# A change to a kernel

A Trainium2 kernel in raw Bass. Each change is traced through the code before it is run; then its result is given, and at the end why.

## The inputs

From the reference program:

~~~python
kernel_name = 'mk_gnn_preln_d1_gnn_r8_ce48a6'
_drawn_inputs = setup_inputs
def setup_inputs(seed: int=0):
    np.random.seed(seed)
    _w = jnp.asarray
    def _rec_inputs():
        import jax
        import jax.numpy as jnp
        _gk = jax.random.key(seed)
        x = -0.000202 + 1 * jax.random.normal(jax.random.fold_in(_gk, 1), (12500, 128), jnp.float32)
        src = jax.random.randint(jax.random.fold_in(_gk, 2), (400000,), 0, 12500, jnp.int32)
        dst = jax.random.randint(jax.random.fold_in(_gk, 3), (400000,), 0, 12500, jnp.int32)
        _o = jnp.argsort(dst, stable=True)
        src = src[_o]
        dst = dst[_o]
        edge_attr_32 = 0.000196303 + 1.00016 * jax.random.normal(jax.random.fold_in(_gk, 11), (400000, 32), jnp.float32)
        return (x, src, dst, edge_attr_32)
    x, src, dst, edge_attr_32 = _rec_inputs()
    def _L0_gnn_setup():
        import jax, jax.numpy as jnp
        import numpy as np
        N, E = (6250, 100000)
        ND, ED, OD = (128, 32, 128)
        key = jax.random.key(seed)
        ks = jax.random.split(key, 12)
        inp = {'x': jax.random.normal(ks[0], (N, ND), dtype=jnp.float32), 'ei': jax.random.randint(ks[1], (2, E), 0, N, dtype=jnp.int64), 'ea': jax.random.normal(ks[2], (E, ED), dtype=jnp.float32), 'w1': jax.random.normal(ks[3], (2 * ND + ED, OD), dtype=jnp.float32) / np.sqrt(2 * ND + ED), 'b1': jnp.zeros((OD,), dtype=jnp.float32), 'w2': jax.random.normal(ks[4], (OD, OD), dtype=jnp.float32) / np.sqrt(OD), 'b2': jnp.zeros((OD,), dtype=jnp.float32), 'w_ih': jax.random.normal(ks[5], (OD, 3 * ND), dtype=jnp.float32) / np.sqrt(OD), 'b_ih': jnp.zeros((3 * ND,), dtype=jnp.float32), 'w_hh': jax.random.normal(ks[6], (ND, 3 * ND), dtype=jnp.float32) / np.sqrt(ND), 'b_hh': jnp.zeros((3 * ND,), dtype=jnp.float32)}
        return inp
    _L0_gnn_all = _L0_gnn_setup()
    _L0_gnn_in = {k: v for k, v in _L0_gnn_all.items() if k in ('w1', 'b1', 'w2', 'b2', 'w_ih', 'b_ih', 'w_hh', 'b_hh')}
    del _L0_gnn_all
    return {'x': x, 'src': src, 'dst': dst, 'edge_attr_32': edge_attr_32, 'L0_gnn_w1': _L0_gnn_in['w1'], 'L0_gnn_b1': _L0_gnn_in['b1'], 'L0_gnn_w2': _L0_gnn_in['w2'], 'L0_gnn_b2': _L0_gnn_in['b2'], 'L0_gnn_w_ih': _L0_gnn_in['w_ih'], 'L0_gnn_b_ih': _L0_gnn_in['b_ih'], 'L0_gnn_w_hh': _L0_gnn_in['w_hh'], 'L0_gnn_b_hh': _L0_gnn_in['b_hh']}
def setup_inputs(seed=0):
    import zlib
    import numpy as np
    out = dict(_drawn_inputs(seed))
    spreads = {'L0_gnn_b1': (0.0, 0.1),
     'L0_gnn_b2': (0.0, 0.1),
     'L0_gnn_b_ih': (0.0, 0.766),
     'L0_gnn_b_hh': (0.0, 0.8)}
    factors = {}
    for name, (base, spread) in spreads.items():
        noise = np.random.default_rng([zlib.crc32(name.encode()), seed]).standard_normal(out[name].shape)
        drawn = base * np.exp(spread * noise) if base else spread * noise
        out[name] = jnp.asarray(drawn.astype(out[name].dtype))
    for name, factor in factors.items():
        out[name] = (out[name] * factor).astype(out[name].dtype)
    return out
~~~

## The kernel

This version passes the check below. Parts that the changes do not touch are left out, as marked.

~~~python
from contextlib import ExitStack
import concourse.bass as bass
from concourse import mybir
ALU = mybir.AluOpType
ACT = mybir.ActivationFunctionType
AX = mybir.AxisListType
F32 = mybir.dt.float32
I32 = mybir.dt.int32
P = 128
EPS = 1e-05
N = 12500
NT = -(-N // P)
# ... lines 13 to 21 stand in the diff
E = 400000
T = 5
G = 5
# ... lines 25 to 30 stand in the diff
WB = P - ED
W = WB - 1
BMAX = N - W
FN = N // CHUNKS
assert FN * CHUNKS == N
LAG = 2
LN = LAG * FN
SETS = ((0, 1, 2), (3, 4))
NSETS = len(SETS)
SET_OF = {s: k for k, members in enumerate(SETS) for s in members}
STARTS = {members[0]: k for k, members in enumerate(SETS)}
ENDS = {members[-1]: k for k, members in enumerate(SETS)}
ONEHOT_PLACE = (0, 1, 2, 0, 1)
# ... lines 44 to 53 stand in the diff
GATES = 3 * D
ROW = D + 4
def gather_tiles(s):
    return T - 1 if s == PICKED else T
def gnn_kernel(nc, x, src_cols, dst_cols, dst_rows, src_tiles, dst_tiles, ea_t, w1, b1, w2, b2, w_ih, b_ih, w_hh, b_hh, out):
    p_rows = nc.dram_tensor("p_rows", [NPAD, D], F32, kind="Internal").ap()
    base_f_dram = nc.dram_tensor("base_f_dram", [CHUNKS, NSETS], F32, kind="Internal").ap()
    base_i_dram = nc.dram_tensor("base_i_dram", [CHUNKS, NSETS], I32, kind="Internal").ap()
    q_rows = nc.dram_tensor("q_rows", [NPAD, D], F32, kind="Internal").ap()
    sum_rows = nc.dram_tensor("sum_rows", [NPAD, ROW], F32, kind="Internal").ap()
    with ExitStack() as ctx:
        def sb(name, shape, dt=F32):
            return ctx.enter_context(nc.sbuf_tensor(name, shape, dt))
        def sem(name):
            return ctx.enter_context(nc.semaphore(name))
        def sems(name, n):
            return [sem(f"{name}{i}") for i in range(n)]
        acc = sb("acc", [P, NPAD])
        xt = acc[:, :].rearrange("p (n f) -> p n f", f=D)
        hT = sb("hT", [P, NPAD])
        low = sb("low", [P, NPAD])
        deg = low[0:1, :]
        SW = NB * D
        stage = [low[:, k * SW:(k + 1) * SW].rearrange("p (n f) -> p n f", f=D) for k in range(2)]
        at = 2 * SW
        dst_nat = low[0:CHUNKS, at:at + G * GE].bitcast(I32)
        at += G * GE
        w1_src = low[:, at:at + D]
        at += D
        w2_sb = low[:, at:at + D]
        at += D
        w2T = low[:, at:at + D]
        at += D
        wih_sb = low[:, at:at + GATES]
# ... lines 88 to 100 stand in the diff
        onehot = sb("onehot", [P, 1 + max(ONEHOT_PLACE), T, WB])
        base_bc = sb("base_bc", [P, CHUNKS * NSETS])
        lhs = sb("lhs", [P, G, T, PGAP])
        dst_row = sb("dst_row", [WB, G, GE], I32)
        node_at = sb("node_at", [P, CHUNKS * NSETS])
# ... lines 106 to 108 left out
        w1_dst = sb("w1_dst", [P, D])
        w1_keep = sb("w1_keep", [P, D])
        picked = sb("picked", [P, P])
        idx = sb("idx", [P, G, T], I32)
        count = sb("count", [WB, G])
        set_count = sb("set_count", [WB, NSETS])
        ident = sb("ident", [P, P])
        iota_w = sb("iota_w", [P, W])
# ... lines 117 to 120 left out
        bih_col = sb("bih_col", [P, 3])
        bhh_col = sb("bhh_col", [P, 3])
        brz_col = sb("brz_col", [P, 2])
        eps_col = sb("eps_col", [P, 1])
        stats = sb("stats", [P, 2, NB, 6])
        mv = sb("mv", [P, 2, NB, 2])
# ... lines 127 to 133 stand in the diff
        base_f = sb("base_f", [P, NSETS])
        base_n = sb("base_n", [P, NSETS], I32)
        viol = sb("viol", [P, 4])
        floor_c = sb("floor_c", [P, 1])
        flag_f = sb("flag_f", [1, 1])
        flag_i = sb("flag_i", [1, 1], I32)
# ... lines 140 to 158 left out
        ps = ctx.enter_context(nc.psum_tensor("ps", [P, 4096], F32))
# ... lines 160 to 164 left out
        gate_ps1 = ps[0:1, 3584:3584 + P]
        q_ps = ps[0:W, 0:D]
        iota_ps = ps[:, 512:512 + W]
        last_ps = [ps[:, b * 512:b * 512 + LN] for b in (0, 1, 2, 4)]
        last_back = ps[0:FN, 3584:3584 + LAG * D].rearrange("p (k f) -> p k f", k=LAG)
# ... lines 170 to 176 stand in the diff
        base_stored, base_bc_in, base_i_in, eps_set, dve_chain = (sem(n) for n in ("base_stored", "base_bc_in", "base_i_in", "eps_set", "dve_chain"))
        w2T_ready, w2T_copied, w2ih_ready, w2ih_copied = (sem(n) for n in ("w2T_ready", "w2T_copied", "w2ih_ready", "w2ih_copied"))
        pad_zeroed, x_tail_in = sem("pad_zeroed"), sem("x_tail_in")
# ... lines 180 to 187 stand in the diff
        idx_in, ea_in, dst_row_in, rows_in = (sems(n, G) for n in ("idx_in", "ea_in", "dst_row_in", "rows_in"))
        onehot_ready, lhs_ready, pre_ready = (sems(n, G) for n in ("onehot_ready", "lhs_ready", "pre_ready"))
        summed, message_ready, seg_ready = (sems(n, G) for n in ("summed", "message_ready", "seg_ready"))
        h_win_ready, q_ready, rhs_ready, acc_added, counted = (sems(n, NSETS) for n in (
            "h_win_ready", "q_ready", "rhs_ready", "acc_added", "counted"))
# ... lines 193 to 203 stand in the diff
        block = ctx.enter_context(nc.Block())
        def wait(eng, s, value):
            if not (isinstance(value, int) and value <= 0):
                eng.wait_ge(s, value)
# ... lines 208 to 212 left out
        def exists(group):
            return group is not None and not (isinstance(group[0], int) and group[0] >= CHUNKS)
# ... lines 215 to 219 left out
        def over_chunks(eng, body, first=0):
# ... lines 221 to 240 left out
        def _(sp):
            def load_x(k, par):
                xv = x[0:(NT - 1) * P, :].rearrange("(n p) f -> p n f", p=P)
                sp.dma_start(xt[:, bass.ds(k * NB, NB), :], xv[:, bass.ds(k * NB, NB), :]).then_inc(x_in[par], 16)
            pv = p_rows.rearrange("(n p) f -> p n f", p=P)
            def store(i, par):
                sp.wait_ge(p_copied[par], i + 1)
                sp.dma_start(pv[:, bass.ds((i * 2 + par) * NB, NB), :], stage[par]).then_inc(p_stored[par], 16)
# ... lines 249 to 251 left out
            load_x(0, 0)
            load_x(1, 1)
            sp.dma_start(w1_src, w1[0:D, :]).then_inc(w1_in, 16)
# ... lines 255 to 260 stand in the diff
            with sp.Fori(0, turns - 1) as i:
                for par in range(2):
                    load_next(i + LOADS_AHEAD, par)
                    store(i, par)
            i = turns - 1
            load_next(i + LOADS_AHEAD, 0)
            store(i, 0)
            k = BATCHES - 1
            sp.wait_ge(x_in[1], k // 2 * 16)
# ... lines 270 to 302 stand in the diff
            def load_group(c, s):
                wait(sp, lhs_ready[s], c)
                sp.dma_start(dst_row[:, s, :], dst_rows[bass.ds(c, 1), s * GE:(s + 1) * GE].to_broadcast([WB, GE])).then_inc(dst_row_in[s], 16)
                wait(sp, pre_ready[s], c)
                sp.dma_start(lhs[WB:P, s, :, 0:P],
                             ea_t[:, bass.ds(c * (G * GE) + s * GE, GE)].rearrange("f (t p) -> f t p", t=T)).then_inc(ea_in[s], 16)
            def chunk(c):
                for s in range(G):
                    ahead = after(c, s, AHEAD)
                    if exists(ahead):
# ... lines 313 to 335 stand in the diff
                    sp.wait_ge(rows_in[s], 16 * gather_tiles(s))
                sp.dma_start(g_b1, b1.unsqueeze(0)).then_inc(g_b1_in, 16)
                with sp.Fori(0, NT) as j:
                    sp.wait_ge(g_q_copied, j + 1)
                    sp.dma_start(q_rows[bass.ds(j * P, P), :], g_q).then_inc(g_q_stored, 16)
                with sp.Fori(0, TILES) as t:
                    sp.wait_ge(g_scattered, t * 16 + 16)
                    sp.dma_start(g_src, src_tiles[bass.ds(t, 1), :].rearrange("o p -> p o")).then_inc(g_src_in, 16)
                    sp.dma_start(g_dst, dst_tiles[bass.ds(t, 1), :].rearrange("o p -> p o")).then_inc(g_dst_in, 16)
                    sp.dma_start(lhs[WB:P, 0, 0, 0:P], ea_t[:, bass.ds(t * P, P)]).then_inc(g_ea_in, 16)
                sp.wait_ge(g_scattered, TILES * 16 + 16)
                def load_sums(j):
                    wait(sp, g_sumsT_ready, j)
                    sp.dma_start(g_sum, sum_rows[bass.ds(j * P, P), :]).then_inc(g_sums_in, 16)
                load_sums(0)
                with sp.Fori(1, NT) as j:
                    load_sums(j)
            choose(sp, fast, general)
        @block.gpsimd
# ... lines 355 to 361 stand in the diff
            pool.wait_ge(ident_zeroed, 1)
            nc.gpsimd.affine_select(out=ident[:], in_=ident[:], compare_op=ALU.not_equal, fill=1.0, base=0,
                                    pattern=[[-1, P]], channel_multiplier=1).then_inc(consts_ready, 1)
            def normalise(i, par, first):
                pool.wait_ge(shift_ready[par], i + 1)
                if not first:
                    pool.wait_ge(xT_ready[par], i)
                k = ACT_FROM - POOL_FROM
                xr = acc[:, bass.ds((i * 2 + par) * (NB * D) + POOL_FROM * D, k * D)].rearrange("p (n f) -> p n f", f=D)
                y = xn[par][:, POOL_FROM * D:ACT_FROM * D].rearrange("p (n f) -> p n f", f=D)
                scale, offset = (v[:, par, POOL_FROM:ACT_FROM].unsqueeze(2).to_broadcast([P, k, D]) for v in (rstd, shift))
                nc.gpsimd.tensor_tensor(y, xr, scale, ALU.mult).then_inc(scaled[par], 1)
                pool.wait_ge(scaled[par], i + 1)
                nc.gpsimd.tensor_tensor(y, y, offset, ALU.add).then_inc(xn_pool_ready[par], 1)
# ... lines 376 to 380 left out
            for par in range(2):
                pool.wait_ge(p_stored[par], BATCHES // 2 * 16)
# ... lines 383 to 427 left out
        def _(act):
            act.dma_start(b2_col[:], b2.unsqueeze(1)).then_inc(bias_in, 16)
            act.dma_start(bih_col[:], b_ih).then_inc(bias_in, 16)
            act.dma_start(bhh_col[:], b_hh).then_inc(bias_in, 16)
# ... lines 432 to 436 left out
            def normalise(i, par, first):
                act.wait_ge(shift_ready[par], i + 1)
                if not first:
                    act.wait_ge(xT_ready[par], i)
                for t in range(ACT_FROM, NB):
                    last = nc.scalar.activation(xn[par][:, t * D:(t + 1) * D],
# ... lines 443 to 453 stand in the diff
                if not first:
                    act.wait_ge(p_stored[par], i * 16)
                nc.scalar.copy(stage[par].rearrange("p n f -> p (n f)"), p_ps[par]).then_inc(p_copied[par], 1)
# ... lines 457 to 502 stand in the diff
            def copy_window(c, k):
                b = nc.values_load(base_i[0:1, bass.ds(c * NSETS + k, 1)], (mybir.EngineType.Activation,), min_val=0, max_val=BMAX,
                                   skip_runtime_bounds_check_because=BASE_IN_RANGE)
                old = set_before(c, k)
                if old:
                    act.wait_ge(q_ready[old[1]], old[0] + 1)
                nc.scalar.copy(h_win[:], hT[:, bass.ds(b, W)]).then_inc(h_win_ready[k], 1)
            def copy_q(c, k):
# ... lines 511 to 526 stand in the diff
                act.wait_ge(summed[s], c + 1)
                m = rows[:, s, 0:gather_tiles(s), :]
                nc.scalar.activation(m, m, ACT.Relu).then_inc(message_ready[s], 1)
                if s == PICKED:
                    nc.scalar.activation(rows[:, s, T - 1, :], pre_ps[s % 2][:, (T - 1) * D:GE], ACT.Relu).then_inc(message_ready[s], 1)
            def load_x_fin(n):
                wait(act, out_ready, n)
                act.dma_start(x_fin[:], x[bass.ds(n * FN, FN), :]).then_inc(x_fin_in, 16)
            def gate_activations(n):
                act.wait_ge(gates_ready, n + 1)
                wait(act, upd_ready, n)
                for g in range(2):
                    last = nc.scalar.activation(rz[:, g, :], gate_ps[:, g, :], ACT.Sigmoid, bias=brz_col[:, g:g + 1])
                last.then_inc(rz_ready, 1)
            def candidate(n):
                act.wait_ge(n_pre_ready, n + 1)
                nc.scalar.activation(cand[:], cand[:], ACT.Tanh, bias=bih_col[:, 2:3]).then_inc(cand_ready, 1)
            def store(n):
                act.wait_ge(out_ready, n + 1)
                act.dma_start(out[bass.ds(n * FN, FN), :], out_fin[:]).then_inc(stored, 16)
            def step(c, s):
# ... lines 548 to 551 left out
                if starting[1] in STARTS and exists(starting):
                    copy_window(starting[0], STARTS[starting[1]])
                if s == 0 and ending is not None:
                    load_x_fin(ending)
# ... lines 556 to 564 stand in the diff
                if s == 4 and ending is not None:
                    store(ending)
            def chunk(c):
# ... lines 568 to 574 left out
            def finish_last():
                n = CHUNKS - LAG
                act.wait_ge(seg_ready[1], CHUNKS)
                act.dma_start(last_x, x[N - LN:N, :].rearrange("(k p) f -> p k f", p=FN)).then_inc(x_fin_in, 16)
                for g in range(2):
                    act.wait_ge(gates_ready, n + 1 + g)
                    nc.scalar.activation(last_rz[:, g, :], last_ps[g], ACT.Sigmoid, bias=brz_col[:, g:g + 1]).then_inc(rz_ready, 1)
# ... lines 582 to 597 left out
            def general():
# ... lines 599 to 609 left out
                with act.Fori(0, TILES) as t:
                    act.wait_ge(g_summed, t + 1)
                    nc.scalar.activation(g_p, g_p, ACT.Relu).then_inc(g_message_ready, 1)
                with act.Fori(0, NT) as j:
                    act.wait_ge(g_sumsT_ready, j + 1)
                    nc.scalar.copy(acc[:, bass.ds(j * P, P)], seg_ps[:, 0:P])
                    nc.scalar.copy(deg[0:1, bass.ds(j * P, P)], gate_ps1[0:1, 0:P]).then_inc(g_sumsT_kept, 1)
# ... lines 617 to 620 left out
        def _(dve):
            chain = [0]
            def link(ins):
                chain[0] += 1
# ... lines 625 to 630 stand in the diff
                if not first:
                    dve.reg_add(turn_reg, i, 1)
                    turn = turn_reg
                dve.wait_ge(x_in[par], i * 16 + 16)
                for t in range(NB):
                    last = nc.vector.bn_stats(stats[:, par, t, :], acc[:, bass.ds((i * 2 + par) * (NB * D) + t * D, D)])
                last.then_inc(stats_done[par], 1)
                dve.wait_ge(eps_set, 1)
                dve.wait_ge(stats_done[par], turn)
                for t in range(NB):
                    last = nc.vector.bn_aggr(mv[:, par, t, :], stats[:, par, t, :])
                last.then_inc(aggr_done[par], 1)
            def scales(i, par, first):
                if not first:
                    dve.wait_ge(xn_pool_ready[par], i)
# ... lines 646 to 650 left out
            def normalise(i, par, first):
                if not first:
                    dve.wait_ge(xT_ready[par], i)
                for t in range(POOL_FROM):
                    last = nc.vector.tensor_scalar(xn[par][:, t * D:(t + 1) * D],
# ... lines 656 to 673 left out
            i = BATCHES // 2 - 1
            dve.wait_ge(x_tail_in, 16)
            statistics(i, 1, False)
# ... lines 677 to 683 stand in the diff
                last = nc.vector.tensor_reduce(gmax[0:CHUNKS, k:k + 1], dn, AX.X, ALU.max)
            link(last)
            link(nc.vector.tensor_scalar(base_f[0:CHUNKS, :], gmin[0:CHUNKS, :], float(BMAX), None, ALU.min))
            nc.vector.tensor_copy(base_n[0:CHUNKS, :], base_f[0:CHUNKS, :]).then_inc(ranges_ready, 1)
            link(nc.vector.tensor_tensor(gmax[0:CHUNKS, :], gmax[0:CHUNKS, :], base_f[0:CHUNKS, :], ALU.subtract))
            nc.vector.tensor_reduce(viol[0:CHUNKS, 0:1], gmax[0:CHUNKS, :], AX.X, ALU.max)
            link(nc.vector.tensor_reduce(viol[0:CHUNKS, 1:2], gmin[0:CHUNKS, :], AX.X, ALU.min))
            nc.vector.tensor_scalar(viol[0:CHUNKS, 0:1], viol[0:CHUNKS, 0:1], float(W - 1), None, ALU.subtract)
# ... lines 692 to 708 stand in the diff
                dve.wait_ge(dst_in, c * 16 + 16)
                wait(dve, onehot_ready[G - 1], c)
                for k, members in enumerate(SETS):
                    tiles = slice(members[0] * T, (members[-1] + 1) * T)
                    last = nc.vector.tensor_scalar(dst_rel[:, tiles], dst_int[:, tiles], base_bc[:, bass.ds(c * NSETS + k, 1)], None,
                                                   ALU.subtract)
                last.then_inc(dst_rel_ready, 1)
            def build_onehot(c, s):
# ... lines 717 to 720 left out
                nc.vector.tensor_tensor(onehot[:, ONEHOT_PLACE[s], :, 0:W],
                                        dst_rel[:, s * T:(s + 1) * T].unsqueeze(2).to_broadcast([P, T, W]),
                                        iota_ps.unsqueeze(1).to_broadcast([P, T, W]), ALU.is_equal).then_inc(onehot_ready[s], 1)
            def build_lhs(c, s):
                dve.wait_ge(dst_row_in[s], c * 16 + 16)
                wait(dve, pre_ready[s], c)
                wait(dve, counted[SET_OF[s]], c)
# ... lines 728 to 730 left out
            def sum_counts(c, k):
                members = SETS[k]
                for s in members:
# ... lines 734 to 749 stand in the diff
                k = gather_tiles(s)
                dve.wait_ge(pre_ready[s], c + 1)
                dve.wait_ge(rows_in[s], c * (16 * k) + 16 * k)
                r = rows[:, s, 0:k, :].rearrange("p t f -> p (t f)")
                nc.vector.tensor_tensor(r, r, pre_ps[s % 2][:, 0:k * D], ALU.add).then_inc(summed[s], 1)
            def add_segments(c, k):
# ... lines 756 to 762 left out
                nc.vector.tensor_tensor(acc[:, bass.ds(b, W)], acc[:, bass.ds(b, W)], sg[:, 0:W], ALU.add).then_inc(acc_added[k], 1)
                nc.vector.tensor_tensor(deg[0:1, bass.ds(b, W)], deg[0:1, bass.ds(b, W)], sg[0:1, W:2 * W],
                                        ALU.add).then_inc(acc_added[k], 1)
# ... lines 766 to 771 left out
            def update(n):
# ... lines 773 to 778 left out
                nc.vector.tensor_tensor(upd[:], upd[:], cand[:], ALU.add).then_inc(upd_ready, 1)
            def residual(n):
                dve.wait_ge(back_ready, n + 1)
                dve.wait_ge(x_fin_in, n * 16 + 16)
                wait(dve, stored, n * 16)
                nc.vector.tensor_tensor(out_fin[:], x_fin[:], back_ps, ALU.add).then_inc(out_ready, 1)
            def step(c, s):
                n, ending = finishing(c)
                done = before(c, s, AHEAD + 1)
                if done and done[1] in ENDS:
                    if isinstance(c, int) and c == 1:
# ... lines 790 to 795 stand in the diff
                    build_lhs(c, s)
                    if s in ENDS:
                        sum_counts(c, ENDS[s])
                if s != 1 and old:
# ... lines 800 to 806 stand in the diff
                if s == 1 and ending is not None:
                    candidate_pre(ending)
# ... lines 809 to 819 left out
            def finish_last():
                n = CHUNKS - LAG
                dve.wait_ge(rz_ready, n + 1)
                nc.vector.scalar_tensor_tensor(out=last_upd, in0=last_ps[3], scalar=bhh_col[:, 2:3], in1=last_rz[:, 0, :],
                                               op0=ALU.add, op1=ALU.mult).then_inc(fin_chain, 1)
# ... lines 825 to 850 left out
            def general():
# ... lines 852 to 854 left out
                with dve.Fori(0, TILES) as t:
# ... lines 856 to 863 left out
                    nc.vector.tensor_copy(g_bc, g_dstf.to_broadcast([P, P])).then_inc(g_bc_ready, 1)
# ... lines 865 to 875 left out
                    then(nc.vector.tensor_tensor(g_p, g_p, pre_ps[0][:, 0:D], ALU.add))
                    assert step[0] == steps
                    nc.vector.tensor_tensor(g_p, g_p, g_q, ALU.add).then_inc(g_summed, 1)
                    nc.vector.tensor_tensor(g_new[:, D:D + 1], g_sum[:, D:D + 1], g_count, ALU.add)
# ... lines 880 to 888 stand in the diff
            pe.wait_ge(consts_ready, 1)
            pe.wait_ge(w1_in, 16)
            def transpose_rows(i, par, first):
                pe.wait_ge(xn_dve_ready[par], i + 1)
                pe.wait_ge(xn_pool_ready[par], i + 1)
                pe.wait_ge(xn_act_ready[par], i + 1)
                if not first:
                    pe.wait_ge(hT_kept[par], i)
                for t in range(NB):
# ... lines 898 to 908 stand in the diff
            transpose_rows(0, 1, True)
# ... lines 910 to 916 stand in the diff
                products(i, 1, False)
            i = BATCHES // 2 - 1
            transpose_rows(i, 1, False)
            products(i, 0, False)
            products(i, 1, False)
# ... lines 922 to 927 stand in the diff
            nc.tensor.matmul(setup_ps[:, 0:GATES], w2T, wih_sb, start=True, stop=True).then_inc(w2ih_ready, 1)
            pe.wait_ge(w2ih_copied, 1)
# ... lines 930 to 937 stand in the diff
                    pe.wait_ge(rhs_ready[old[1]], old[0] + 1)
                pe.wait_ge(h_win_ready[k], c + 1)
                nc.tensor.matmul(q_ps, h_win[:], w1_dst[:], start=True, stop=True).then_inc(q_ready[k], 1)
            def pre_activation(c, s):
                old = before(c, s, {0: 1, 1: 3}.get(s, 2))
                if old and old[1] == PICKED:
                    pe.wait_ge(message_ready[PICKED], old[0] * 2 + 2)
# ... lines 945 to 950 left out
                for t in range(T):
                    gathered = t < gather_tiles(s)
# ... lines 953 to 960 stand in the diff
                k = SET_OF[s]
                pe.wait_ge(onehot_ready[s], c + 1)
                pe.wait_ge(message_ready[s], c * 2 + 2 if s == PICKED else c + 1)
# ... lines 964 to 966 left out
                first, last = s in STARTS, s in ENDS
# ... lines 968 to 974 left out
            def gates(n):
                if not (isinstance(n, int) and n == 0):
                    wait(pe, out_ready, n)
                a, d, h = (v[:, bass.ds(n * FN, FN)] for v in (acc, deg, hT))
                for g in range(3):
                    cols = slice(g * D, (g + 1) * D)
                    nc.tensor.matmul(gate_ps[:, g, :], w2ih[:, cols], a, start=True, stop=False)
                    last = nc.tensor.matmul(gate_ps[:, g, :], b2ih[0:1, cols], d, start=False, stop=(g == 2))
# ... lines 983 to 1011 left out
            def fast():
# ... lines 1013 to 1030 left out
                for g in (2, 0, 1):
                    cols = slice(g * D, (g + 1) * D)
                    nc.tensor.matmul(last_ps[g], w2ih[:, cols], a, start=(g == 2), stop=False)
                    last = nc.tensor.matmul(last_ps[g], b2ih[0:1, cols], d, start=False, stop=True)
# ... lines 1035 to 1039 left out
                for k in range(LAG):
                    last = nc.tensor.transpose(last_back[:, k, :], last_upd[:, k * FN:(k + 1) * FN], ident[:])
# ... lines 1042 to 1088 left out
        "src_tiles": _np.ascontiguousarray(src.reshape(TILES, P)),
# ... lines 1090 to 1104 left out
~~~

## The check

Each version is built for the chip and then run in the instruction-level simulator with its race detector on. The run must end, and the outputs must be finite and agree with the reference within bounds. A version can fail by a data race, a semaphore race, a deadlock, NaN or inf, wrong values, a read of memory that it has not written, or a refusal by the build. The simulator fills memory that was never written with NaN and refuses most reads of bytes that still belong to an earlier tile.

## Change 1, to the kernel above

~~~diff
--- before.py
+++ after.py
@@ -13,9 +13,8 @@
 NPAD = NT * P
 NB = 7
 LOADS_AHEAD = 4
-N_ZERO_DVE = N // 3
-POOL_FROM = 2
-ACT_FROM = 6
+POOL_FROM = 1
+ACT_FROM = 5
 BATCHES = NT // NB
 TAIL = N - (NT - 1) * P
 assert BATCHES % 2 == 0 and BATCHES * NB == NT
@@ -25,6 +24,7 @@
 GE = T * P
 GROUPS = E // GE
 CHUNKS = GROUPS // G
+EVEN = CHUNKS // 16 * 16
 TILES = GROUPS * T
 assert CHUNKS * G * GE == E
 ED = 32
@@ -44,10 +44,10 @@
 AHEAD = 3
 PGAP = P + 4
 PICKED = 3
-PICKS_DVE = (8, 8, 8, 8, 0)
-PICKS_ACT = (24, 24, 24, 24, 0)
-N_DVE, N_ACT = sum(PICKS_DVE), sum(PICKS_ACT)
-assert N_DVE + N_ACT == P
+PICKS_DVE = ((0, 8), (32, 8), (64, 8), (96, 8))
+PICKS_ACT = ((8, 24), (40, 24), (72, 24), (104, 24))
+TURN_PICKS = tuple((d[0], d[1] + a[1]) for d, a in zip(PICKS_DVE, PICKS_ACT))
+assert sorted(e for first, n in PICKS_DVE + PICKS_ACT for e in range(first, first + n)) == list(range(P))
 IN_RANGE = "src holds node indices, 0 to N - 1"
 BASE_IN_RANGE = "the window's base is a least node index, and a minimum holds it at BMAX"
 D = 128
@@ -88,13 +88,11 @@
         at += GATES
         xn = [low[:, at + k * NB * D:at + (k + 1) * NB * D] for k in range(2)]
         at += 2 * NB * D
-        hT_batch = [low[:, at + k * NB * D:at + (k + 1) * NB * D] for k in range(2)]
-        at += 2 * NB * D
         base_i = low[ED:ED + 1, at:at + CHUNKS * NSETS].bitcast(I32)
         at += CHUNKS * NSETS
         assert at <= NPAD
-        pick_dve = low[2 * ED:2 * ED + 1, 0:CHUNKS * N_DVE].bitcast(I32)
-        pick_act = low[3 * ED:3 * ED + 1, 0:CHUNKS * N_ACT].bitcast(I32)
+        picks = low[2 * ED:2 * ED + 1, NPAD - P:NPAD].bitcast(I32)
+        assert at <= NPAD - P
         dst_int = sb("dst_int", [P, G * T], I32)
         dst_rel = sb("dst_rel", [P, G * T])
         rows = sb("rows", [P, G, T, D])
@@ -127,7 +125,6 @@
         std = sb("std", [P, 2, NB])
         rstd = sb("rstd", [P, 2, NB])
         table_load = sb("table_load", [P, 1])
-        zero_col = sb("zero_col", [P, 1])
         shift = sb("shift", [P, 2, NB])
         gmin = sb("gmin", [P, NSETS])
         gmax = sb("gmax", [P, NSETS])
@@ -170,7 +167,7 @@
         xT_ps = [ps[:, k * 1024:k * 1024 + NB * D] for k in range(2)]
         p_ps = [ps[:, 2048 + k * 1024:2048 + k * 1024 + NB * D] for k in range(2)]
         setup_ps = ps[:, 0:512]
-        violT_ps = ps[0:1, 4096 - P:4096 - P + CHUNKS]
+        violT_ps = ps[0:1, 1536:1536 + CHUNKS]
         w1_in, weights_in, bias_in, dst_in, dstn_in = (sem(n) for n in ("w1_in", "weights_in", "bias_in", "dst_in", "dstn_in"))
         ident_zeroed, consts_ready, ranges_ready, viol_ready, violT_ready, flag_ready = (sem(n) for n in (
             "ident_zeroed", "consts_ready", "ranges_ready", "viol_ready", "violT_ready", "flag_ready"))
@@ -180,8 +177,8 @@
         x_in = sems("x_in", 2)
         stats_done, aggr_done, std_ready, rstd_done, shift_ready = (sems(n, 2) for n in (
             "stats_done", "aggr_done", "std_ready", "rstd_done", "shift_ready"))
-        scaled, xn_dve_ready, xn_pool_ready, xn_act_ready, xT_ready, hT_ready, hT_kept = (sems(n, 2) for n in (
-            "scaled", "xn_dve_ready", "xn_pool_ready", "xn_act_ready", "xT_ready", "hT_ready", "hT_kept"))
+        scaled, xn_dve_ready, xn_pool_ready, xn_act_ready, xT_ready, hT_kept = (sems(n, 2) for n in (
+            "scaled", "xn_dve_ready", "xn_pool_ready", "xn_act_ready", "xT_ready", "hT_kept"))
         p_ready, p_copied, p_stored = (sems(n, 2) for n in ("p_ready", "p_copied", "p_stored"))
         dst_rel_ready, ones_set, acc_zeroed, deg_zeroed, iota_kept = (sem(n) for n in (
             "dst_rel_ready", "ones_set", "acc_zeroed", "deg_zeroed", "iota_kept"))
@@ -193,11 +190,12 @@
         gates_ready, rz_ready, n_pre_ready, cand_ready, upd_ready, back_ready, out_ready, x_fin_in, stored = (sem(n) for n in (
             "gates_ready", "rz_ready", "n_pre_ready", "cand_ready", "upd_ready", "back_ready", "out_ready", "x_fin_in", "stored"))
         fin_chain = sem("fin_chain")
-        pick_in, picked_dve, picked_act = (sem(n) for n in ("pick_in", "picked_dve", "picked_act"))
+        picked_dve, picked_act = (sem(n) for n in ("picked_dve", "picked_act"))
+        pick_in = sems("pick_in", len(TURN_PICKS))
         g_zeroed, g_mask_set, g_scattered, g_chain, g_b1_in = (sem(n) for n in ("g_zeroed", "g_mask_set", "g_scattered", "g_chain", "g_b1_in"))
         g_h_ready, g_q_ready, g_q_copied, g_q_stored = (sem(n) for n in ("g_h_ready", "g_q_ready", "g_q_copied", "g_q_stored"))
-        g_src_in, g_dst_in = (sem(n) for n in ("g_src_in", "g_dst_in"))
-        g_gathered = sems("g_gathered", 3)
+        g_src_in, g_dst_in = pick_in[3], sem("g_dst_in")
+        g_gathered = pick_in[0:3]
         g_bc_ready, g_bcT_ready, g_new_ready = (sem(n) for n in ("g_bc_ready", "g_bcT_ready", "g_new_ready"))
         g_ea_in, g_pre_ready, g_summed, g_message_ready, g_seg_ready = (v[0] for v in (ea_in, pre_ready, summed, message_ready, seg_ready))
         g_sums_in, g_sumsT_ready, g_sumsT_kept = (sem(n) for n in ("g_sums_in", "g_sumsT_ready", "g_sumsT_kept"))
@@ -255,6 +253,11 @@
             for i in range(1, LOADS_AHEAD):
                 for par in range(2):
                     load_next(i, par)
+            def load_indices(c, s):
+                wait(sp, rows_in[s], c * (16 * gather_tiles(s)))
+                sp.dma_start(idx[:, s, :], src_cols[bass.ds(c * (G * P) + s * P, P), :]).then_inc(idx_in[s], 16)
+            for s in range(G):
+                load_indices(0, s)
             sp.wait_ge(pad_zeroed, 1)
             sp.dma_start(xt[0:TAIL, NT - 1, :], x[(NT - 1) * P:N, :]).then_inc(x_tail_in, 16)
             turns = BATCHES // 2 - LOADS_AHEAD
@@ -270,33 +273,29 @@
             xv = x[0:(NT - 1) * P, :].rearrange("(n p) f -> p n f", p=P)
             sp.dma_start(xt[:, k * NB:NT - 1, :], xv[:, k * NB:NT - 1, :]).then_inc(x_in[1], 16)
             store(i, 1)
-            def load_indices(c, s):
-                wait(sp, rows_in[s], c * (16 * gather_tiles(s)))
-                sp.dma_start(idx[:, s, :], src_cols[bass.ds(c * (G * P) + s * P, P), :]).then_inc(idx_in[s], 16)
-            for s in range(G):
-                load_indices(0, s)
-            part = G * GE // LOADS_AHEAD
-            def load_ranges(k):
-                sp.dma_start(dst_nat[:, k * part:(k + 1) * part], dst_rows[:, k * part:(k + 1) * part]).then_inc(dstn_in, 16)
             store(turns + 0, 0)
-            load_ranges(0)
-            load_ranges(1)
             store(turns + 0, 1)
+            store(turns + 1, 0)
+            store(turns + 1, 1)
+            store(turns + 2, 0)
+            store(turns + 2, 1)
+            store(turns + 3, 0)
+            store(turns + 3, 1)
+            for first, last in ((0, EVEN), (EVEN, CHUNKS)):
+                sp.dma_start(dst_nat[first:last, :], dst_rows[first:last, :]).then_inc(dstn_in, 16)
+            sp.dma_start(w1_dst[:], w1[D:2 * D, :]).then_inc(weights_in, 16)
             sp.dma_start(rhs[WB:P, :, :], w1[2 * D:2 * D + ED, :].unsqueeze(1).to_broadcast([ED, NSETS, D])).then_inc(weights_in, 16)
             sp.dma_start(rhs[W:WB, :, :], b1.unsqueeze(0).unsqueeze(0).to_broadcast([1, NSETS, D])).then_inc(weights_in, 16)
-            store(turns + 1, 0)
-            load_ranges(2)
-            store(turns + 1, 1)
-            sp.dma_start(w1_dst[:], w1[D:2 * D, :]).then_inc(weights_in, 16)
             sp.dma_start(w2_sb, w2).then_inc(weights_in, 16)
-            store(turns + 2, 0)
-            load_ranges(3)
-            store(turns + 2, 1)
             sp.dma_start(wih_sb, w_ih).then_inc(weights_in, 16)
+            sp.dma_start(w1_keep[:], w1[0:D, :]).then_inc(weights_in, 16)
             sp.dma_start(whh_sb[:], w_hh).then_inc(weights_in, 16)
-            store(turns + 3, 0)
-            store(turns + 3, 1)
-            sp.dma_start(w1_keep[:], w1[0:D, :]).then_inc(weights_in, 16)
+            nodes_of = src_tiles.rearrange("(c k) p -> c k p", k=G * T)[:, PICKED * T + T - 1, :]
+            def load_picks(c, s):
+                wait(sp, picked_act, (c - 1) * len(TURN_PICKS) + s + 1)
+                wait(sp, picked_dve, (c - 1) * len(TURN_PICKS) + s + 1)
+                first, n = TURN_PICKS[s]
+                sp.dma_start(picks[:, first:first + n], nodes_of[bass.ds(c, 1), first:first + n]).then_inc(pick_in[s], 16)
             def load_destinations(c):
                 wait(sp, dst_rel_ready, c)
                 sp.dma_start(dst_int[:], dst_cols[:, bass.ds(c * (G * T), G * T)]).then_inc(dst_in, 16)
@@ -313,23 +312,23 @@
                         if not (isinstance(ahead[0], int) and ahead[0] == 0):
                             load_indices(*ahead)
                         load_group(*ahead)
+                        if ahead[1] < len(TURN_PICKS) and not (isinstance(ahead[0], int) and ahead[0] == 0):
+                            load_picks(*ahead)
                     if s == 2 and exists((c + 1, 0)):
                         load_destinations(c + 1)
             def fast():
                 load_destinations(0)
                 for s in range(AHEAD):
                     load_group(0, s)
-                sp.wait_ge(acc_zeroed, 2)
+                for s in range(len(TURN_PICKS)):
+                    load_picks(0, s)
+                sp.wait_ge(acc_zeroed, 1)
                 for par in range(2):
                     sp.wait_ge(p_stored[par], BATCHES // 2 * 16)
-                    sp.wait_ge(hT_kept[par], BATCHES // 2)
-                sp.dma_start(deg[0:1, 0:N], acc[0:1, 0:N]).then_inc(deg_zeroed, 16)
+                    sp.wait_ge(xT_ready[par], BATCHES // 2)
                 sp.wait_ge(ranges_ready, 1)
                 sp.wait_ge(w2ih_copied, 2)
-                tile = PICKED * T + T - 1
-                nodes = src_tiles.rearrange("(c k) p -> k c p", k=G * T)[tile:tile + 1, :, :]
-                for row, first, last in ((pick_dve, 0, N_DVE), (pick_act, N_DVE, P)):
-                    sp.dma_start(row.rearrange("o (c e) -> o c e", e=last - first), nodes[:, :, first:last]).then_inc(pick_in, 16)
+                sp.dma_start(deg[0:1, 0:N], acc[0:1, 0:N]).then_inc(deg_zeroed, 16)
                 over_chunks(sp, chunk)
             def general():
                 for s in range(G):
@@ -355,7 +354,6 @@
         def _(pool):
             nc.gpsimd.memset(ident[:], 0.0).then_inc(ident_zeroed, 1)
             nc.gpsimd.memset(xt[:, NT - 1, :], 0.0).then_inc(pad_zeroed, 1)
-            nc.gpsimd.memset(zero_col[:], 0.0)
             nc.gpsimd.iota(iota_w[:], [[1, W]], base=0, channel_multiplier=0, allow_small_or_imprecise_dtypes=True)
             nc.gpsimd.iota(iota_p[:], [[1, 1]], base=0, channel_multiplier=1, allow_small_or_imprecise_dtypes=True)
             nc.gpsimd.iota(floor_c[:], [[1, 1]], base=-FN, channel_multiplier=FN, allow_small_or_imprecise_dtypes=True)
@@ -443,11 +441,8 @@
                                                 acc[:, bass.ds((i * 2 + par) * (NB * D) + t * D, D)], ACT.Identity,
                                                 bias=shift[:, par, t:t + 1], scale=rstd[:, par, t:t + 1])
                 last.then_inc(xn_act_ready[par], 1)
-            def relu_tiles(i, par, first):
+            def relu_tiles(i, par):
                 act.wait_ge(xT_ready[par], i + 1)
-                if not first:
-                    act.wait_ge(p_ready[par], i)
-                nc.scalar.activation(hT_batch[par], xT_ps[par], ACT.Relu).then_inc(hT_ready[par], 1)
                 nc.scalar.activation(hT[:, bass.ds((i * 2 + par) * (NB * D), NB * D)], xT_ps[par], ACT.Relu).then_inc(hT_kept[par], 1)
             def copy_products(i, par, first):
                 act.wait_ge(p_ready[par], i + 1)
@@ -457,46 +452,44 @@
             def turn(i, first):
                 deviation(i, 1)
                 normalise(i, 0, False)
-                relu_tiles(i - 1, 1, first)
+                relu_tiles(i - 1, 1)
                 copy_products(i - 1, 0, first)
                 deviation(i + 1, 0)
                 normalise(i, 1, False)
-                relu_tiles(i, 0, False)
+                relu_tiles(i, 0)
                 copy_products(i - 1, 1, first)
             deviation(0, 0)
             deviation(0, 1)
             normalise(0, 0, True)
             deviation(1, 0)
             normalise(0, 1, True)
-            relu_tiles(0, 0, True)
+            relu_tiles(0, 0)
             turn(1, True)
             with act.Fori(2, BATCHES // 2 - 1) as i:
                 turn(i, False)
             i = BATCHES // 2 - 1
             deviation(i, 1)
             normalise(i, 0, False)
-            relu_tiles(i - 1, 1, False)
+            relu_tiles(i - 1, 1)
             copy_products(i - 1, 0, False)
             normalise(i, 1, False)
-            relu_tiles(i, 0, False)
+            relu_tiles(i, 0)
             copy_products(i - 1, 1, False)
-            relu_tiles(i, 1, False)
+            relu_tiles(i, 1)
             copy_products(i, 0, False)
             copy_products(i, 1, False)
+            act.wait_ge(ranges_ready, 1)
+            act.dma_start(base_f_dram, base_f[0:CHUNKS, :]).then_inc(base_stored, 16)
+            act.dma_start(base_i_dram, base_n[0:CHUNKS, :]).then_inc(base_stored, 16)
             act.wait_ge(w2T_ready, 1)
             nc.scalar.copy(w2T, setup_ps[:, 0:D]).then_inc(w2T_copied, 1)
+            act.wait_ge(base_stored, 32)
+            act.dma_start(base_i, base_i_dram.rearrange("(o c) g -> o (c g)", o=1)).then_inc(base_i_in, 16)
+            act.dma_start(base_bc[:], base_f_dram.rearrange("(o c) g -> o (c g)", o=1).to_broadcast([P, CHUNKS * NSETS])).then_inc(base_bc_in, 16)
             act.wait_ge(w2ih_ready, 1)
             nc.scalar.copy(w2ih[:], setup_ps[:, 0:GATES]).then_inc(w2ih_copied, 1)
             act.wait_ge(w2ih_ready, 2)
             nc.scalar.copy(b2ih[:], setup_ps[0:1, 0:GATES]).then_inc(w2ih_copied, 1)
-            act.wait_ge(ranges_ready, 1)
-            act.dma_start(base_f_dram, base_f[0:CHUNKS, :]).then_inc(base_stored, 16)
-            act.dma_start(base_i_dram, base_n[0:CHUNKS, :]).then_inc(base_stored, 16)
-            act.wait_ge(base_stored, 32)
-            act.dma_start(base_i, base_i_dram.rearrange("(o c) g -> o (c g)", o=1)).then_inc(base_i_in, 16)
-            act.dma_start(base_bc[:], base_f_dram.rearrange("(o c) g -> o (c g)", o=1).to_broadcast([P, CHUNKS * NSETS])).then_inc(base_bc_in, 16)
-            act.wait_ge(consts_ready, 1)
-            nc.scalar.copy(acc[:, N_ZERO_DVE:N], zero_col[:].to_broadcast([P, N - N_ZERO_DVE])).then_inc(acc_zeroed, 1)
             act.wait_ge(base_i_in, 16)
             for par in range(2):
                 act.wait_ge(hT_kept[par], BATCHES // 2)
@@ -511,16 +504,17 @@
                 act.wait_ge(q_ready[k], c + 1)
                 wait(act, pre_ready[SETS[k][-1]], c)
                 nc.scalar.copy(rhs[0:W, k, :], q_ps).then_inc(rhs_ready[k], 1)
+            def wait_picks(c, s):
+                act.wait_ge(pick_in[s], c * 16 + 16)
+                wait(act, pre_ready[PICKED], c)
             def load_picks(c, s):
-                if isinstance(c, int) and c == 0:
-                    act.wait_ge(pick_in, 32)
+                first, n = PICKS_ACT[s]
                 _, nodes = nc.values_load_multi_w_load_instructions(
-                    pick_act[0:1, bass.ds(c * N_ACT + sum(PICKS_ACT[:s]), PICKS_ACT[s])], (mybir.EngineType.Activation,),
+                    picks[0:1, first:first + n], (mybir.EngineType.Activation,),
                     min_val=0, max_val=N - 1, skip_runtime_bounds_check_because=IN_RANGE)
                 return nodes
             def pick_columns(c, s, nodes):
-                wait(act, pre_ready[PICKED], c)
-                for e, node in enumerate(nodes, N_DVE + sum(PICKS_ACT[:s])):
+                for e, node in enumerate(nodes, PICKS_ACT[s][0]):
                     last = nc.scalar.copy(picked[:, e:e + 1], hT[:, bass.ds(node, 1)])
                 last.then_inc(picked_act, 1)
             def relu_message(c, s):
@@ -556,9 +550,12 @@
                 if s == 2 and ending is not None:
                     candidate(ending)
                 old = before(c, s, 2)
+                picking = exists((c, s)) and s < len(PICKS_ACT)
+                if picking:
+                    wait_picks(c, s)
                 if old:
                     relu_message(*old)
-                if exists((c, s)) and PICKS_ACT[s]:
+                if picking:
                     pick_columns(c, s, load_picks(c, s))
                 if s == 0 and ending is not None:
                     gate_activations(ending)
@@ -625,6 +622,7 @@
                 ins.then_inc(dve_chain, 1)
                 dve.wait_ge(dve_chain, chain[0])
             nc.vector.memset(eps_col[:], EPS).then_inc(eps_set, 1)
+            nc.vector.memset(lhs[2 * ED:WB, :, :, 0:P], 1.0).then_inc(ones_set, 1)
             turn_reg = dve.alloc_register("turn")
             def statistics(i, par, first):
                 turn = 1
@@ -677,7 +675,15 @@
             normalise(i, 0, False)
             scales(i, 1, False)
             normalise(i, 1, False)
-            dve.wait_ge(dstn_in, 16 * LOADS_AHEAD)
+            for par in range(2):
+                dve.wait_ge(xT_ready[par], BATCHES // 2)
+            nc.vector.memset(acc[:, 0:N], 0.0).then_inc(acc_zeroed, 1)
+            dve.wait_ge(bias_in, 48)
+            nc.vector.tensor_tensor(brz_col[:], bih_col[:, 0:2], bhh_col[:, 0:2], ALU.add)
+            dve.wait_ge(hT_kept[0], BATCHES // 2)
+            dve.wait_ge(consts_ready, 1)
+            nc.vector.tensor_copy(iota_ps, iota_w[:]).then_inc(iota_kept, 1)
+            dve.wait_ge(dstn_in, 32)
             for k, members in enumerate(SETS):
                 dn = dst_nat[:, members[0] * GE:(members[-1] + 1) * GE]
                 nc.vector.tensor_reduce(gmin[0:CHUNKS, k:k + 1], dn, AX.X, ALU.min)
@@ -692,17 +698,12 @@
             dve.wait_ge(consts_ready, 1)
             link(nc.vector.tensor_tensor(viol[0:CHUNKS, 1:2], floor_c[0:CHUNKS, :], viol[0:CHUNKS, 1:2], ALU.subtract))
             nc.vector.tensor_tensor(viol[0:CHUNKS, 2:3], viol[0:CHUNKS, 0:1], viol[0:CHUNKS, 1:2], ALU.max).then_inc(viol_ready, 1)
-            for par in range(2):
-                dve.wait_ge(xT_ready[par], BATCHES // 2)
-            nc.vector.memset(acc[:, 0:N_ZERO_DVE], 0.0).then_inc(acc_zeroed, 1)
-            dve.wait_ge(bias_in, 48)
-            nc.vector.tensor_tensor(brz_col[:], bih_col[:, 0:2], bhh_col[:, 0:2], ALU.add)
+            dve.wait_ge(violT_ready, 1)
+            link(nc.vector.tensor_reduce(flag_f[:], violT_ps, AX.X, ALU.max))
+            nc.vector.tensor_scalar(flag_i[:], flag_f[:], 0.0, None, ALU.is_gt).then_inc(flag_ready, 1)
             dve.wait_ge(base_bc_in, 16)
             dve.wait_ge(base_i_in, 16)
             nc.vector.tensor_scalar(node_at[:], base_bc[:], iota_p[:], None, ALU.add).then_inc(ones_set, 1)
-            nc.vector.memset(lhs[2 * ED:WB, :, :, 0:P], 1.0).then_inc(ones_set, 1)
-            dve.wait_ge(hT_kept[0], BATCHES // 2)
-            nc.vector.tensor_copy(iota_ps, iota_w[:]).then_inc(iota_kept, 1)
             dve.wait_ge(ones_set, 2)
             dve.wait_ge(iota_kept, 1)
             def relative(c):
@@ -734,16 +735,17 @@
                     dve.wait_ge(lhs_ready[s], c + 1)
                 wait(dve, seg_ready[members[-1]], c)
                 nc.vector.tensor_reduce(set_count[0:W, k:k + 1], count[0:W, members[0]:members[-1] + 1], AX.X, ALU.add).then_inc(counted[k], 1)
+            def wait_picks(c, s):
+                dve.wait_ge(pick_in[s], c * 16 + 16)
+                wait(dve, pre_ready[PICKED], c)
             def load_picks(c, s):
-                if isinstance(c, int) and c == 0:
-                    dve.wait_ge(pick_in, 32)
+                first, n = PICKS_DVE[s]
                 _, nodes = nc.values_load_multi_w_load_instructions(
-                    pick_dve[0:1, bass.ds(c * N_DVE + sum(PICKS_DVE[:s]), PICKS_DVE[s])], (mybir.EngineType.DVE,),
+                    picks[0:1, first:first + n], (mybir.EngineType.DVE,),
                     min_val=0, max_val=N - 1, skip_runtime_bounds_check_because=IN_RANGE)
                 return nodes
             def pick_columns(c, s, nodes):
-                wait(dve, pre_ready[PICKED], c)
-                for e, node in enumerate(nodes, sum(PICKS_DVE[:s])):
+                for e, node in enumerate(nodes, PICKS_DVE[s][0]):
                     last = nc.vector.tensor_copy(picked[:, e:e + 1], hT[:, bass.ds(node, 1)])
                 last.then_inc(picked_dve, 1)
             def add_pre(c, s):
@@ -790,6 +792,9 @@
                         dve.wait_ge(deg_zeroed, 16)
                     add_segments(done[0], ENDS[done[1]])
                 old = before(c, s, 2)
+                picking = exists((c, s)) and s < len(PICKS_DVE)
+                if picking:
+                    wait_picks(c, s)
                 if s == 1 and old:
                     add_pre(*old)
                 if exists((c, s)):
@@ -800,7 +805,7 @@
                     add_pre(*old)
                 if old:
                     build_onehot(*old)
-                if exists((c, s)) and PICKS_DVE[s]:
+                if picking:
                     pick_columns(c, s, load_picks(c, s))
                 if s == 1 and exists((c, s)):
                     relative(c)
@@ -880,9 +885,6 @@
                     dve.wait_ge(g_seg_ready, t + 1)
                     nc.vector.tensor_tensor(g_new[:, 0:D], g_sum[:, 0:D], seg_ps[:, 0:D], ALU.add).then_inc(g_new_ready, 1)
                 over_fin(dve, fin)
-            dve.wait_ge(violT_ready, 1)
-            link(nc.vector.tensor_reduce(flag_f[:], violT_ps, AX.X, ALU.max))
-            nc.vector.tensor_scalar(flag_i[:], flag_f[:], 0.0, None, ALU.is_gt).then_inc(flag_ready, 1)
             choose(dve, fast, general)
         @block.tensor
         def _(pe):
@@ -898,11 +900,11 @@
                     last = nc.tensor.transpose(xT_ps[par][:, t * D:(t + 1) * D], xn[par][:, t * D:(t + 1) * D], ident[:])
                 last.then_inc(xT_ready[par], 1)
             def products(i, par, first):
-                pe.wait_ge(hT_ready[par], i + 1)
+                pe.wait_ge(hT_kept[par], i + 1)
                 if not first:
                     pe.wait_ge(p_copied[par], i)
                 for t in range(NB):
-                    last = nc.tensor.matmul(p_ps[par][:, t * D:(t + 1) * D], hT_batch[par][:, t * D:(t + 1) * D], w1_src,
+                    last = nc.tensor.matmul(p_ps[par][:, t * D:(t + 1) * D], hT[:, (i * 2 + par) * (NB * D) + t * D:(i * 2 + par) * (NB * D) + (t + 1) * D], w1_src,
                                             start=True, stop=True)
                 last.then_inc(p_ready[par], 1)
             transpose_rows(0, 0, True)
@@ -910,7 +912,7 @@
             products(0, 0, True)
             transpose_rows(1, 0, False)
             products(0, 1, True)
-            with pe.Fori(1, BATCHES // 2 - 1) as i:
+            for i in range(1, BATCHES // 2 - 1):
                 transpose_rows(i, 1, False)
                 products(i, 0, False)
                 transpose_rows(i + 1, 0, False)
@@ -922,6 +924,8 @@
             for par in range(2):
                 pe.wait_ge(hT_kept[par], BATCHES // 2)
                 pe.wait_ge(p_copied[par], BATCHES // 2)
+            pe.wait_ge(viol_ready, 1)
+            nc.tensor.transpose(violT_ps, viol[0:CHUNKS, 2:3], ident[0:CHUNKS, 0:CHUNKS]).then_inc(violT_ready, 1)
             pe.wait_ge(weights_in, 16 * 7)
             nc.tensor.transpose(setup_ps[:, 0:D], w2_sb, ident[:]).then_inc(w2T_ready, 1)
             pe.wait_ge(w2T_copied, 1)
@@ -930,8 +934,6 @@
             pe.wait_ge(bias_in, 48)
             nc.tensor.matmul(setup_ps[0:1, 0:GATES], b2_col[:], wih_sb, start=True, stop=True).then_inc(w2ih_ready, 1)
             pe.wait_ge(w2ih_copied, 2)
-            pe.wait_ge(viol_ready, 1)
-            nc.tensor.transpose(violT_ps, viol[0:CHUNKS, 2:3], ident[0:CHUNKS, 0:CHUNKS]).then_inc(violT_ready, 1)
             def window_product(c, k):
                 old = set_before(c, k)
                 if old:
@@ -953,8 +955,8 @@
                     last = nc.tensor.matmul(pre_ps[s % 2][:, t * D:(t + 1) * D], lhs[:, s, t, 0:P],
                                             rhs[:, k, :], start=True, stop=gathered)
                     if not gathered:
-                        pe.wait_ge(picked_dve, (c + 1) * sum(n > 0 for n in PICKS_DVE))
-                        pe.wait_ge(picked_act, (c + 1) * sum(n > 0 for n in PICKS_ACT))
+                        pe.wait_ge(picked_dve, (c + 1) * len(PICKS_DVE))
+                        pe.wait_ge(picked_act, (c + 1) * len(PICKS_ACT))
                         last = nc.tensor.matmul(pre_ps[s % 2][:, t * D:(t + 1) * D], picked[:], w1_keep[:], start=False, stop=True)
                 last.then_inc(pre_ready[s], 1)
             def segment_sums(c, s):
~~~

### Trace

1. Hunks in order.
 - Constants: `POOL_FROM` 2→1, `ACT_FROM` 6→5, `N_ZERO_DVE` gone, `EVEN` new, the `PICKS_*` tables become (first, count) pairs.
 - `low`: `hT_batch` removed, `base_i` moves down, `pick_dve`/`pick_act` become one 128-wide row `picks` on partition 64; `zero_col` removed.
 - `violT_ps` moves to column 1536.
 - Semaphores: `hT_ready` removed, `pick_in` becomes four, `g_src_in` and `g_gathered` alias them.
 - SP: indices loaded early, stores before `dst_nat`, weights reordered, `load_picks` per turn, changed waits before the `deg` DMA.
 - Pool: `zero_col` memset removed.
 - ACT: a single Relu into `hT`; base DMAs earlier; zeroing of `acc` removed; `wait_picks` split out.
 - DVE: `lhs` memset first, whole `acc` memset, `iota_ps` earlier, flag earlier, `wait_picks` split out.
 - PE: `products` reads `hT`, loop unrolled, `violT` transpose earlier.

2. Sizes. N = 12500, NT = 98, NPAD = 12544, BATCHES = 14, CHUNKS = 125, EVEN = 112, W = 95. In `low`: two stages 1792, `dst_nat` to 4992, the three 128-wide pieces to 5376, `wih_sb` to 5760, `xn` to 7552, `base_i` to 7802. `assert at <= NPAD - P` is 7802 <= 12416. `picks` takes columns 12416..12543 on partition 64, beyond every other setup piece, and `deg` is partition 0. No overlap.

3. Normalise split. DVE has tile 0, Pool tiles 1..4 (k = 4), ACT tiles 5 and 6. All seven are covered once, and both `xr` and `y` in Pool use the same constants.

4. Does dropping `hT_batch` lose an order? `relu_tiles` writes `hT` columns (i*2+par)*896 once and increments `hT_kept[par]`. `products(i, par)` waits `hT_kept[par]` at i+1, then reads exactly `(i * 2 + par) * (NB * D) + t * D`. First: i=0, par 0, columns 0..895. Middle: i=3, par 1, columns 6272..7167. Last: i=6, par 1, columns 11648..12543, the end of `hT`. The removed `p_ready` wait protected only the reused batch buffer; `hT` is not rewritten. `xT_ps` reuse remains guarded by `pe.wait_ge(hT_kept[par], i)`.
 The PE range 1..5 keeps the old trips. Operands are 128×128 fp32 in SBUF and output lies in PSUM, so this closes.

5. SP during setup. `turns` = 3; the stores after the loop are i = 3..6 for both parities, and the loop with its tail gives 0..2. Counts agree with the 7*16 waited on `p_stored`. `load_indices(0, s)` waits on nothing at c = 0 and `idx` is its own tensor. `dstn_in` gets two increments of 16 and is awaited only at 32; rows 0..111 and 112..124 cover all 125. `weights_in` has seven DMAs, matching `16 * 7`.

6. Startup cycle? DVE waits `xT_ready` (PE), `hT_kept[0]` (ACT), then `dstn_in`, which follows SP's last store, which needs `p_copied`. None of PE, ACT or SP needs `ranges_ready` before that. ACT next needs `ranges_ready`; PE needs `viol_ready`, produced by DVE without ACT's base DMAs. DVE then waits `violT_ready`, which PE gives before waiting for weights. DVE then waits `base_bc_in`; ACT reaches that DMA after `w2T_ready`, which needs only SP's weights. No cycle.

7. Is `acc` zeroed too early? The memset follows `xT_ready[par] >= 7` for both. Those transposes waited for `xn` from DVE, Pool and ACT, so all reads of `x` are finished; the tail DMA was awaited by `x_tail_in`. `acc_zeroed` now has one increment and SP waits for 1. Use of that name in the left-out lines cannot be read.

8. The `deg` DMA writes partition 0 of `low`, columns 0..12499. Occupants there: stages and, through the products, `w1_src` (`p_stored`), `dst_nat` (`ranges_ready`), `w2_sb`, `w2T`, `wih_sb` (`w2ih_copied` 2), `xn` (`xT_ready`). `base_i` sits on partition 32 and `hT_batch` is gone, so the dropped `hT_kept` wait is not needed here. Its source `acc[0:1]` is altered only after `dve.wait_ge(deg_zeroed, 16)`.

9. PSUM. `violT_ps` is columns 1536..1660, bank 3, formerly `xT_ps[1]`. PE waits both `hT_kept` and both `p_copied` at 7 first, so ACT has left it. DVE reads after `violT_ready`; PE meanwhile writes `setup_ps`, bank 0. The Trainium skill's PSUM page makes collisions a matter of bank and quadrant; these differ.
 `iota_ps` is columns 512..606, bank 1, last used by `xT_ps[0]`; `hT_kept[0] >= 7` releases it. PE may still be on banks 4..7 then, and banks 3 and 0 later. `iota_w` is waited for through `consts_ready`. Main-path use follows `choose`, after `flag_ready`.

10. Early `lhs` memset. Rows 64..95 become 1.0 before any other writer. `ones_set` gets two DVE increments, and `dve.wait_ge(ones_set, 2)` precedes `build_lhs`; DMA touches rows 96..127. No missing row of ones. `brz_col` reads both biases after `bias_in` 48. The `link` numbering follows trace order, so moving the flag code keeps it consistent.

11. Picks, data. Turn s loads 32 nodes: s = 0 gives 0..31, DVE takes 0..7, ACT 8..31; s = 3 gives 96..127, DVE 96..103, ACT 104..127. The list assert covers 128. Tile `PICKED * T + T - 1` is 19 of 25 per chunk; `nodes_of[c]` matches the old source. DVE reads `hT` after `violT_ready`, whose transpose followed both `hT_kept`, so the `hT` bytes are ordered.

12. Picks, overwrite. Could SP replace a row before it is read? For chunk c SP waits both `picked_*` at (c-1)*4+s+1. c=1, s=0 waits 1, reached after chunk 0's turn 0; c=2, s=3 waits 8; c=124, s=3 waits 496. The increment sits on the last copy, after the register loads its operands need. Each `pick_in[s]` has at most one DMA in flight, awaited at c*16+16 (16, 32, ..., 2000), so different increments cannot mix.

13. Picks, deadlock? `ahead` is three steps on. At SP step (c,0) picks (c,3) need turn (c-1,3); at (c,2) picks (c+1,0) need turn (c,0), already supplied at SP step (c-1,2). Chunk 0 is loaded in `fast`, and `ahead[0] == 0` is skipped.
 The earlier `wait(..., pre_ready[PICKED], c)` bites at s = 0. On DVE it precedes `build_lhs(c,0)` and `add_pre(c-1,3)`; PE's `pre_activation(c-1,3)` needs `picked_*` at 4c, given in step (c-1,3), and `lhs` of that step, both earlier. It also needs the copied `q`, whose place in ACT's step is left out. On ACT the wait precedes `relu_message(c-1,3)`, which depends on `summed[3]` and so already on that `pre_ready`. Nothing shown waits backward.

14. General path. `pick_in` is incremented only by `load_picks` inside `fast`, so its aliases start from 0 in `general`. Net semaphore count falls by two or more.

15. Weighing. The riskiest new access is SP's rewriting of the single `picks` row beside two engines' register loads; the two `picked_*` waits close it. Next is `deg` over `low` partition 0, closed occupant by occupant in step 8. No fault is found in printed lines; what remains is a stale use in omitted lines. The forecast is a pass.

Verdict before the run: it passes the check (chance of passing: 83 in 100).

### Result

The version passed the check. It also gave the right result on a Trainium2 chip.

## Why change 1 passed

A near version failed with a data race:

~~~text
RaceCondition: Serialization hazard (Pool instruction with Q7 core 4 writing SBUF partitions 64-79 then Pool instruction with Q7 core 0 writing SBUF partitions 64-79): the earlier instruction is Pool instruction #11 and engine Pool is only synchronized with Pool instructions through #5 when the current instruction issues; two Q7 cores both reading, or both writing, the same 16 SBUF partitions at the same time can corrupt data and hang the Pool engine (seen on trn2 hardware). Make the Pool engine wait for the earlier instruction's completion before it issues the current one.
Earlier instruction:
[cut]
~~~

From that version to this one:

~~~diff
--- before.py
+++ after.py
@@ -291,9 +291,10 @@
             sp.dma_start(w1_keep[:], w1[0:D, :]).then_inc(weights_in, 16)
             sp.dma_start(whh_sb[:], w_hh).then_inc(weights_in, 16)
+            nodes_of = src_tiles.rearrange("(c k) p -> c k p", k=G * T)[:, PICKED * T + T - 1, :]
             def load_picks(c, s):
                 wait(sp, picked_act, (c - 1) * len(TURN_PICKS) + s + 1)
                 wait(sp, picked_dve, (c - 1) * len(TURN_PICKS) + s + 1)
                 first, n = TURN_PICKS[s]
-                sp.dma_start(picks[:, first:first + n], src_tiles[bass.ds(c * (G * T) + PICKED * T + T - 1, 1), first:first + n]).then_inc(pick_in[s], 16)
+                sp.dma_start(picks[:, first:first + n], nodes_of[bass.ds(c, 1), first:first + n]).then_inc(pick_in[s], 16)
             def load_destinations(c):
                 wait(sp, dst_rel_ready, c)
@@ -360,5 +361,4 @@
             nc.gpsimd.affine_select(out=ident[:], in_=ident[:], compare_op=ALU.not_equal, fill=1.0, base=0,
                                     pattern=[[-1, P]], channel_multiplier=1).then_inc(consts_ready, 1)
-            nc.gpsimd.memset(lhs[2 * ED:WB, :, :, 0:P], 1.0).then_inc(ones_set, 1)
             def normalise(i, par, first):
                 pool.wait_ge(shift_ready[par], i + 1)
@@ -623,4 +623,5 @@
                 dve.wait_ge(dve_chain, chain[0])
             nc.vector.memset(eps_col[:], EPS).then_inc(eps_set, 1)
+            nc.vector.memset(lhs[2 * ED:WB, :, :, 0:P], 1.0).then_inc(ones_set, 1)
             turn_reg = dve.alloc_register("turn")
             def statistics(i, par, first):
~~~

The easiest place to break was the early fill of the ones rows, `lhs[2 * ED:WB, :, :, 0:P]`, partitions 64 to 95. The change moves it to the start of the kernel. In this version it stays on the Vector engine: `nc.vector.memset(lhs[2 * ED:WB, :, :, 0:P], 1.0).then_inc(ones_set, 1)`.

The near version issued the same memset as `nc.gpsimd.memset`, directly behind the `affine_select` on `ident`. Cores are counted from the operand's start partition. In a Pool instruction starting at 0, core 4 writes 64-79; in the memset starting at 64, core 0 writes 64-79. The message names exactly those cores and partitions. Pool was synchronized only through #5, while the earlier instruction was #11. The pair's names are cut; the later one is likely this memset and the earlier likely the `affine_select`.

The buffers differ, so no byte is shared. The rule, from the message, is that two cores must not both write the same 16 partitions at once. The GPSIMD page agrees that consecutive Pool instructions are no barrier between cores.

On the Vector engine the pair does not exist. `dve.wait_ge(ones_set, 2)` still orders the fill before `build_lhs`. The `nodes_of` hunk does not bear on the message.

The trace in hindsight. The forecast was right. The single-row `picks` reuse in step 12, named riskiest in step 15, is rightly closed: its waits recount to 1, 8 and 496, and `pick_in` ends at 2000. Step 10 checked the rows and counts of the moved memset, but not what its engine spares it, which is where the near version failed.

Step 6 is false in "`w2T_ready`, which needs only SP's weights": that transpose also stands behind `pe.wait_ge(viol_ready, 1)` and the `violT_ps` transpose. There is still no cycle.

Steps 7 and 13 leaned on left-out lines, the other uses of `acc_zeroed` and ACT's `copy_q`. The simulator pass settles those two doubts for the simulator, and the chip run gave the right result.

To carry over. When a fill that starts at a nonzero partition is moved early or to another engine, check whether it lands on Pool behind an instruction with a different start partition and no completion wait: where the two cover the same partitions, different cores then write the same 16 partitions even though the buffers differ.
